# A change to a kernel

A Trainium2 kernel in raw Bass. Each change is traced through the code before it is run; then its result is given, and at the end why.

## The inputs

From the reference program:

~~~python
kernel_name = 'mk_prb_d2_jaxref_r8_1374e3'
~~~

The reference program's inputs, by name, type and shape:

~~~text
L0_attn_x: float32 [32, 256, 128]
L0_attn_W_qkv: float32 [128, 384]
L0_attn_W_out: float32 [128, 128]
L0_ffn_router_w: float32 [64, 128]
L0_ffn_e_bias: float32 [64]
L0_ffn_Wg: float32 [64, 128, 64]
L0_ffn_Wu: float32 [64, 128, 64]
L0_ffn_Wd: float32 [64, 64, 128]
L0_ffn_SWg: float32 [128, 128]
L0_ffn_SWu: float32 [128, 128]
L0_ffn_SWd: float32 [128, 128]
L1_attn_Wq: float32 [128, 128]
L1_attn_bq: float32 [128]
L1_attn_Wk: float32 [128, 128]
L1_attn_bk: float32 [128]
L1_attn_Wv: float32 [128, 128]
L1_attn_bv: float32 [128]
L1_attn_Wm1: float32 [256, 128]
L1_attn_bm1: float32 [128]
L1_attn_Wm2: float32 [128, 128]
L1_attn_bm2: float32 [128]
L1_attn_Wo: float32 [256, 128]
L1_attn_bo: float32 [128]
L1_ffn_gate_w: float32 [8, 128]
L1_ffn_w1: float32 [8, 256, 128]
L1_ffn_w2: float32 [8, 128, 256]
L1_ffn_w3: float32 [8, 256, 128]
~~~

## The kernel

This version passes the check below. Parts that the changes do not touch are left out, as marked.

~~~python
from contextlib import ExitStack
import concourse.bass as bass
import numpy as np
from concourse import mybir
FP32 = mybir.dt.float32
FP32R = mybir.dt.float32r
INT32 = mybir.dt.int32
ALU = mybir.AluOpType
ACT = mybir.ActivationFunctionType
AX = mybir.AxisListType.X
P = 128
SEQ = 256
TOKENS = 32 * SEQ
CHUNK = 512
ROWS = CHUNK // P
SEQS = CHUNK // SEQ
CHUNKS = TOKENS // CHUNK
HEADS, HEAD = 16, 8
ROPE_BASE = 500000.0
EXPERTS0, FF0, GROUPS0, TOP_GROUPS0, TOP0, SCALE0 = 64, 64, 8, 4, 8, 2.5
EXPERTS1, FF1, TOP1 = 8, 256, 2
WINDOW, TOP_KEYS = 4, 8
# ... lines 23 to 26 left out
FAR = -1.0e30
CHOSEN = -5.0e29
EPS_LN, EPS_DEN, EPS_W = 1e-5, 1e-6, 1e-20
KEYS = [(0, P), (P, SEQ)]
KEYCOLS = P + SEQ
STAGES_W = 10
DOWN_PART = 11
RING = 4
LAG = 3
TILES_UNDER_XS, TILES_UNDER_XST, TILES_UNDER_WEIGHTS = 9, 15, 27
HBUFS = 4
COEF_TILES = 4
COEF_RING = 3
COEF_LOADS = PAIRS0 // COEF_TILES
TILES = CHUNKS * TILES0
SPARSE = CHUNKS - 1
SPARE1 = EXPERTS1 - 1
BLOCKS1 = TOP1 * SPARSE + SPARE1
REGION = SPARSE * CHUNK
SLOTS = EXPERTS1 * REGION + SPARE1 * CHUNK
SPARSE_UNITS = BLOCKS1 * HALVES1
UNITS1 = SPARSE_UNITS + PARTS1
STEPS = TILES + UNITS1 + 8
ROW1 = P + 2
COMBINE = UNITS1 - 3
COMBINED = STEPS - TILES - COMBINE
KEY0 = 1 << 17
BUFS1 = 5
XPLACES = 8
XBUFS = 3
YRING = 7
SPLITS = TILES0 + PARTS1
ATTENTION0 = [(1, "keys0"), (2, "values0"), (2, "k_rope"), (5, "q"), (6, "q_cos"), (6, "q_swap"), (7, "q_sin"), (8, "q_min"),
              (12, "feat_exp"), (13, "q_feat"), (14, "k_feat"), (16, "kvsum"), (17, "kvmask"), (19, "num0"), (20, "num1"), (20, "mix0"),
              (24, "mix1"), (26, "mixT")]
FINISH0 = [(3, "yT"), (4, "y_add")]
ROUTE0 = [(0, "stats0"), (2, "norm0"), (4, "xT0"), (5, "x_lo0"), (8, "logit0"), (10, "score_exp"), (12, "sigmoid0"), (14, "sigmoid1"),
          (18, "choice"), (18, "pair4"), (19, "pair2"), (20, "pair1"), (21, "gtop"), (22, "gstrike"), (23, "groups"), (24, "top8"),
          (25, "strike"), (26, "weigh"), (28, "coefT")]
ROUTE0_SECOND = [(at + 2 if at < 10 else at + 1 if at < 14 else at, what) for at, what in ROUTE0]
ROUTE1 = [(5, "stats1"), (7, "norm1"), (8, "xT1"), (9, "x_lo1"), (10, "vl0"), (10, "vl1"), (11, "top1"), (12, "gate_exp"), (23, "softmax"), (30, "select"),
          (31, "prefix"), (39, "rank"), (40, "key"), (41, "first2"), (42, "slot"), (43, "send0"), (45, "send1"), (47, "send2"), (48, "send3"),
          (49, "send4"), (51, "send5"), (53, "send6"), (54, "send7")]
ROUTE1_LAST = [(5, "stats1"), (7, "norm1"), (8, "xT1"), (9, "x_lo1"), (10, "vl0"), (10, "vl1"), (11, "top1"), (12, "gate_exp"), (14, "softmax"), (15, "select"),
               (16, "prefix"), (17, "rank"), (18, "key"), (19, "first2"), (20, "slot"), (20, "table"), (21, "send0"), (21, "send1"), (22, "send2"), (22, "send3"),
               (23, "send4"), (23, "send5"), (24, "send6"), (24, "send7")]
ROUTE1_DENSE = [(5, "stats1"), (7, "norm1"), (8, "xT1"), (9, "x_lo1"), (10, "vl0"), (10, "vl1"), (11, "top1"), (12, "gate_exp"), (23, "softmax"), (28, "select"),
                (30, "gates"), (33, "gatesT")]
ATTENTION1 = [(10, "q1"), (11, "v1"), (12, "s0"), (13, "s0_mask"), (13, "s1"), (14, "s1_mask"), (15, "top"), (16, "strike0"), (17, "strike1"),
              (18, "attend_exp"), (21, "sum0"), (22, "sum1"), (23, "p0"), (23, "near"), (24, "p1"), (24, "self"), (25, "add1"), (26, "hear1"), (26, "mixa"),
              (26, "add2"), (27, "hear2"), (27, "mixa_add"), (27, "add3"), (28, "hear3"), (28, "add4"), (29, "hear4"), (32, "mixl"), (32, "mixl_add")]
ATTENTION1_UNITS = [(at if what == "v1" else at + 2, what) for at, what in ATTENTION1]
PREP1 = [(28, "w1"), (29, "fold"), (30, "fold_lo"), (31, "zero")]
FIRST_ROWS = [(-5, "xsT", 0), (-4, "xs_lo", 0), (-3, "xsT", 1), (-2, "xs_lo", 1)]
PROLOGUE = ["stats0", "norm0", "split", "split", "xT0", "split", "x_lo0", "split", "logit0", "split", "score_exp", "split", "gate0", "gate1",
            "sigmoid0", "sigmoid1", "choice", "pair4", "pair2", "pair1", "gtop", "gstrike", "groups", "top8", "strike", "weigh", "keys0",
            "coefT", "up0", "up1", "values0", "split", "split", "k_rope", "q", "q_cos", "split", "q_swap", "split"]
TILES_FIRST = 2
SPLITS_BEFORE = PROLOGUE.count("split")
SPLITS_FROM = 4
SPLITS_BEHIND = [[g - SPLITS_FROM + SPLITS_BEFORE] * (SPLITS_FROM <= g < TILES0 + SPLITS_FROM - SPLITS_BEFORE) +
                 [TILES0 + g // 2] * (g % 2 == 0 and g < 2 * PARTS1) for g in range(TILES0)]
SPLIT_ORDER = list(range(SPLITS_BEFORE)) + [part for parts in SPLITS_BEHIND for part in parts]
EARLY0 = [(1, "q_sin"), (1, "q_min"), (5, "feat_exp"), (7, "q_feat"), (8, "k_feat"), (10, "kvsum"), (11, "kvmask"), (12, "num0"), (13, "num1"), (13, "mix0"),
          (14, "mix1"), (16, "mixT")]
TAKES = {"xT0": "x_lo0", "logit0": "score_exp", "coefT": "coefT", "keys0": "keys0", "values0": "values0",
         "q": "q_cos", "q_swap": "q_sin", "kvsum": "kvmask", "num0": "mix0", "num1": "mix1", "mixT": "mixT", "yT": "y_add", "fold": "fold_lo",
         "xT1": "x_lo1", "vl0": "v1", "vl1": "v1", "rank": "key", "q1": "q1", "s0": "s0_mask", "s1": "s1_mask", "p0": "p0",
         "p1": "p1", "near": "near", "self": "add4", "mixa": "mixa_add", "mixl": "mixl_add", "xsT": "xs_lo", "ysT": "ys",
         "gatesT": "gatesT"}
def make_plan():
    plan = [[] for _ in range(STEPS)]
    prologue = []
    n = 0
    for what in PROLOGUE:
        if what == "split":
            prologue.append((what, n))
            n += 1
        else:
            prologue.append((what, 0))
    for g in range(TILES):
        c, j = divmod(g, TILES0)
        steps = [(FINISH0, c - 1)] if c > 0 else []
        steps += [(ATTENTION0 if c > 0 else EARLY0, c)]
        steps += [(ROUTE0 if c > 0 else ROUTE0_SECOND, c + 1)] if c + 1 < CHUNKS else []
        steps += [(ROUTE1 if c < SPARSE else ROUTE1_LAST, c - 1), (ATTENTION1, c - 1)] if c > 0 else [(PREP1, 0)]
        plan[g] += [(what, c - 2) for at, what in ROUTE1 if at == j + TILES0 and c > 1]
        plan[g] += [(what, key) for table, key in steps for at, what in table if at == j]
        if c == 0:
            plan[g] += [("split", SPLIT_ORDER.index(part)) for part in SPLITS_BEHIND[j]]
    for at, what, key in FIRST_ROWS:
        plan[TILES + at].append((what, key))
    for u, steps in enumerate(plan[TILES:]):
        t, f = divmod(u, HALVES1)
        if f == 0 and 3 <= t < BLOCKS1 + 3:
            steps += [("ys", t - 3)] + [(f"put{r}", t - 3) for r in range(ROWS)]
        if t + 2 < BLOCKS1:
            steps.append(("xs_lo" if f else "xsT", t + 2))
        if f == 1 and 2 <= t < BLOCKS1 + 2:
            steps.append(("ysT", t - 2))
        steps += [(what, CHUNKS - 1) for table in (FINISH0, ROUTE1_DENSE, ATTENTION1_UNITS) for at, what in table if at == u]
        steps += [("combine", c) for c in range(COMBINED) if u == COMBINE + c]
        steps += [(what, BLOCKS1) for at, what in ((3, "ysT"), (4, "last")) if u == UNITS1 - 1 + at]
    used, count, held, free = {}, [0, 0, 0], {}, [0, 1, 2]
    for g, steps in enumerate([prologue] + plan):
        for what, key in steps:
# ... lines 133 to 140 left out
def build_program(nc, x, ffn_w, att0_w, att0_f, att0_c, e_bias, att1_w, att1_f, att1_b, att1_c, common_c, out):
    ctx = ExitStack()
    with ctx:
        def sb(name, shape, dtype=FP32, within=ctx):
            return within.enter_context(nc.sbuf_tensor(name, [P] + list(shape), dtype))
        def sem(name):
            return ctx.enter_context(nc.semaphore(name))
        def dram(name, shape, dtype=FP32):
            return nc.dram_tensor(name, tuple(shape), dtype, kind="Internal").ap()
        slots_x = dram("slots_x", [SLOTS, ROW1])
        y_kept = dram("y_kept", [TOP1 * TOKENS + BLOCKS1 * CHUNK, P])
        x1_kept = dram("x1_kept", [CHUNKS, P, CHUNK])
        coef_kept = dram("coef_kept", [CHUNKS, EXPERTS0, CHUNK])
# ... lines 154 to 167 left out
        k_low = mix_a
        common = sb("common", [3 * P + 8 + 16 + 64 + BLOCKS1 + ROWS])
        ident, neg_before, neg_ones = common[:, 0:P], common[:, P:2 * P], common[:, 2 * P:3 * P]
        region0, steps16, upto8, numbers, row_of = (common[:, 3 * P + a:3 * P + b] for a, b in (
            (0, 8), (8, 24), (24, 88), (88, 88 + BLOCKS1), (88 + BLOCKS1, 88 + BLOCKS1 + ROWS)))
        w_out = sb("w_out", [P])
        stats = sb("stats", [2, ROWS, 6])
# ... lines 175 to 199 left out
        g_top = sb("g_top", [ROWS, 8])
        g_four = sb("g_four", [ROWS, 8])
        g_m = sb("g_m", [ROWS, GROUPS0])
        best0 = sb("best0", [ROWS, 8])
        wsum0 = sb("wsum0", [ROWS])
        causal = sb("causal", [KEYCOLS])
        w1 = sb("w1", [2, 3 * P], FP32R)
        w_vl = sb("w_vl", [P + EXPERTS1 + 2])
        w_local = sb("w_local", [P])
        b1 = sb("b1", [6])
        b_q, b_k, b_v, b_m1, b_m2, b_o = (b1[:, n:n + 1] for n in range(6))
        b_qk, b_qb = b_q, b_k
        q_key_bias = sb("q_key_bias", [ROWS])
        best1 = sb("best1", [ROWS, 8])
        top_neg = sb("top_neg", [ROWS])
        psum1 = sb("psum1", [ROWS])
        gate = sb("gate", [ROWS, EXPERTS1])
        gtop = sb("gtop", [ROWS, 8])
        gtwo = sb("gtwo", [ROWS, 8])
        gleft = sb("gleft", [ROWS, EXPERTS1])
        gsel = sb("gsel", [ROWS + 1, EXPERTS1])
        gsum = sb("gsum", [ROWS])
        gbefore = sb("gbefore", [ROWS + 1, EXPERTS1])
        left = sb("left", [EXPERTS1])
        gkey = sb("gkey", [ROWS, EXPERTS1])
        gkeys = sb("gkeys", [ROWS, 8])
        gmatch = sb("gmatch", [ROWS, TOP1, EXPERTS1])
        gw = sb("gw", [ROWS, TOP1])
        slot_of = sb("slot_of", [ROWS, TOP1], INT32)
        counted = sb("counted", [EXPERTS1, 16])
        tiles_e = sb("tiles_e", [EXPERTS1])
        upto = sb("upto", [EXPERTS1, EXPERTS1])
        ends = sb("ends", [EXPERTS1])
        past = sb("past", [BLOCKS1, EXPERTS1])
        expert_of = sb("expert_of", [BLOCKS1])
        begins = sb("begins", [BLOCKS1])
        y_to = sb("y_to", [XPLACES, ROWS], INT32)
        y_past = sb("y_past", [ROWS])
        y_row = sb("y_row", [XPLACES, ROWS])
        block_row = sb("block_row", [BLOCKS1], INT32)
        block_w = sb("block_w", [BLOCKS1], INT32)
        early = ExitStack()
        w_raw = sb("w_raw", [STAGES_W, 2, P], within=early)
        w_split = sb("w_split", [2, 2, 2, P], FP32R, within=early)
        raw1 = sb("raw1", [4 * P + EXPERTS1], within=early)
        f1 = sb("f1", [4 * P], within=early)
        w_m2T, w_ol, w_og, w_kT = (f1[:, n * P:(n + 1) * P] for n in range(4))
        early.close()
        qT = sb("qT", [CHUNK])
        kT = sb("kT", [CHUNK])
        v1 = sb("v1", [CHUNK])
        scores = sb("scores", [SEQS, KEYCOLS])
        rest = sb("rest", [SEQS, KEYCOLS])
        near = sb("near", [SEQS, WINDOW + SEQ])
        msg = sb("msg", [3, CHUNK])
        ffn0 = ExitStack()
        w_gu = sb("w_gu", [TILES0, 2, 2, P], FP32R, within=ffn0)
        w_dn = sb("w_dn", [TILES0, P], within=ffn0)
        ffn0.close()
        at_rows = ExitStack()
        xs = sb("xs", [XPLACES, ROWS, ROW1], within=at_rows)
        xsT = sb("xsT", [XBUFS, 2, CHUNK], FP32R, within=at_rows)
        at_rows.close()
        y_back = sb("y_back", [XPLACES * ROWS * ROW1 + XBUFS * 2 * CHUNK])[:, 0:YRING * TOP1 * CHUNK].rearrange("p (b k n) -> p b k n", b=YRING, k=TOP1)
        w_block = sb("w_block", [BUFS1, HALVES1, 2, 2, P], FP32R)
        w_down = sb("w_down", [BUFS1, HALVES1, P])
        ys = sb("ys", [BUFS1, ROWS, P])
        x1_back = sb("x1_back", [SPARSE - 6, CHUNK])
        raw0 = silu_h[:, :, :].rearrange("p a b -> p (a b)")[:, 0:2 * P]
        def bank(name):
            return ctx.enter_context(nc.psum_tensor(name, [P, CHUNK], FP32))
        ps_gate = [bank("ps_gate0"), bank("ps_gate1")]
        ps_up = [bank("ps_up0"), bank("ps_up1")]
# ... lines 273 to 281 left out
        sent = [sem("sent0"), sem("sent1")]
        wb_in, wd_in = ([sem(f"{n}{b}") for b in range(BUFS1)] for n in ("wb_in", "wd_in"))
        xs_in, landed = ([sem(f"{n}{b}") for b in range(XPLACES)] for n in ("xs_in", "landed"))
        y_in = [sem(f"y_in{n}") for n in range(YRING)]
        pe_gate, pe_up, pe_down, pe_mix = (sem(n) for n in ("pe_gate", "pe_up", "pe_down", "pe_mix"))
# ... lines 287 to 305 left out
        dve_add, act_msg, pool_heard = (sem(n) for n in ("dve_add", "act_msg", "pool_heard"))
        act_xshi, dve_y_row, pool_y_to, dve_out, dve_last = (sem(n) for n in ("act_xshi", "dve_y_row", "pool_y_to", "dve_out", "dve_last"))
        dve_own = sem("dve_own")
        prologue, plan, used = make_plan()
        def done(what, key):
            b, n = used[what, key]
            return side_done[b], n + 1
        def read(what, key):
            b, n = used[what, key]
            return side_read[b], n + 1
        def wait_bank(eng, what, key):
            b, n = used[what, key]
            if n > 0:
                eng.wait_ge(side_read[b], n)
            return ps_side[b]
        def side_bank(what, key):
            return ps_side[used[what, key][0]]
        def f32(ap):
            return ap.bitcast(FP32)
        def seqs(ap):
            return ap.rearrange("p (s t) -> p s t", s=SEQS)
        def sent_all(eng, c):
            eng.wait_ge(sent[c % 2], 16 * TOP1 * ROWS * (c // 2 + 1))
        def x1_at(c):
            if c < SPARSE - 6:
                return x1_back[:, c]
            if c < SPARSE - 2:
                return coef_b[:, 2, c - SPARSE + 6]
            return (kf, qf)[c - SPARSE + 2][:, :]
        def pair(s):
            return range(2 * s, 2 * s + 2)
        def by_row(ap):
            return ap.rearrange("p (r e) -> p r e", r=ROWS)
        def flat(ap):
            return ap.rearrange("p r d -> p (r d)")
        def tile_of(g):
            return divmod(g, TILES0)
        def scaled_before(g):
            if g >= TILES:
                return CHUNKS * PAIRS0 + max(g - TILES - SPARSE_UNITS, 0)
            c, j = tile_of(g)
            return c * PAIRS0 + j
        def dense(g):
            return TILES + SPARSE_UNITS <= g < TILES + UNITS1
        def scaled(g):
            return dense(g) or g < TILES and g % TILES0 < PAIRS0
# ... lines 352 to 357 left out
        def sync(eng):
            def load_weights(n):
                eng.dma_start(w_raw[:, n % STAGES_W], ffn_w[SPLIT_ORDER[n], :, 0:2 * P].rearrange("p (k d) -> p k d", k=2)).then_inc(w_in[n % STAGES_W], 16)
            def load_x(c):
                eng.dma_start(xres[:, c % RING], x_rows[c]).then_inc(x_in[c % RING], 16)
            def clear(c):
                if c == 0:
                    eng.wait_ge(pool_clear, 2)
                    eng.dma_start(slots_x[EXPERTS1 * REGION:].rearrange("(p m r) d -> p m (r d)", p=P, m=SPARE1),
                                  flat(empty).unsqueeze(1).to_broadcast([P, SPARE1, ROWS * ROW1])).then_inc(zero_out, 16)
                rows = slots_x[0:EXPERTS1 * REGION].rearrange("(e c p r) d -> c p e (r d)", e=EXPERTS1, c=SPARSE, p=P)[c]
                eng.wait_ge(zero_out, 16 * (c + 1))
                eng.dma_start(rows, flat(empty).unsqueeze(1).to_broadcast([P, EXPERTS1, ROWS * ROW1])).then_inc(zero_out, 16)
# ... lines 371 to 379 left out
            def load_down(n):
                these = slice(n * DOWN_PART, (n + 1) * DOWN_PART)
                eng.dma_start(w_dn[:, these], ffn_w[these, :, 2 * P:].rearrange("n p d -> p n d")).then_inc(w_dn_in[n], 16)
            def load_rest(n):
                if n == 1:
# ... lines 385 to 400 left out
            def keep_coef(c):
                eng.wait_ge(*read("coefT", c))
                eng.dma_start(coef_kept[c], coefT[0:EXPERTS0, :]).then_inc(coef_out, 16)
                eng.wait_ge(coef_out, 16 * (c + 1))
            def load_coef_tile(k):
                rows = coef_kept[0].rearrange("(t h) n -> h t n", h=2)
                for h in range(2):
                    eng.dma_start(coef_b[h * FF0:(h + 1) * FF0, 0, k], rows[h, k].partition_broadcast(FF0)).then_inc(coef_first[k], 16)
# ... lines 409 to 431 left out
            def keep_x1(c):
                eng.wait_ge(*read("mixl", c))
                eng.dma_start(x1_kept[c], flat(xres[:, c % RING])).then_inc(x1_out, 16)
            def load_x1(c):
                eng.dma_start(x1_at(c), x1_kept[c]).then_inc(x1_in, 16)
            def load_y(c):
                if c >= YRING:
                    eng.wait_ge(dve_out, c - YRING + 1)
                eng.dma_start(y_back[:, c % YRING], y_rows[c]).then_inc(y_in[c % YRING], 16)
            def store_out(c):
                eng.wait_ge(dve_out, c + 1)
                eng.dma_start(out_rows[c], x1_at(c).rearrange("p (r d) -> p r d", r=ROWS)).then_inc(stored, 16)
# ... lines 444 to 471 left out
            for t in range(BLOCKS1 + EXPERTS1 - BUFS1):
# ... lines 473 to 484 left out
                if t == 20:
                    eng.wait_ge(gates_out, 16)
                    for q in range(2):
                        eng.dma_start(coef_b[:, q], gates_kept[q * COEF_TILES:(q + 1) * COEF_TILES].partition_broadcast(P)).then_inc(gates_in, 16)
            eng.wait_ge(pe_up, TILES + SPARSE_UNITS)
            for b in range(XPLACES):
                eng.wait_ge(landed[b], 16 * ROWS * len(range(b, BLOCKS1, XPLACES)))
            for c in range(YRING):
                load_y(c)
# ... lines 494 to 501 left out
        def load_coef(eng, c, k):
            q = c * COEF_LOADS + k
            if q >= COEF_RING:
                eng.wait_ge(dve_h, COEF_TILES * (q - COEF_RING + 1))
            rows = coef_kept[c].rearrange("(t h) n -> h t n", h=2)
            for h in range(2):
                eng.dma_start(coef_b[h * FF0:(h + 1) * FF0, q % COEF_RING],
                              rows[h, k * COEF_TILES:(k + 1) * COEF_TILES].partition_broadcast(FF0)).then_inc(coef_in[q % COEF_RING], 16)
        def load_rows(eng, t):
            if t >= XPLACES:
                eng.wait_ge(*read("ysT", t - XPLACES))
            row = eng.value_load(block_row[0:1, t:t + 1], min_val=0, max_val=SLOTS - CHUNK)
            eng.dma_start(flat(xs[:, t % XPLACES]), slots_x[bass.ds(row, CHUNK)].rearrange("(p r) d -> p (r d)", p=P)).then_inc(xs_in[t % XPLACES], 16)
        def load_weights1(eng, t):
            if t >= BUFS1:
                eng.wait_ge(pe_down, TILES + HALVES1 * (t - BUFS1 + 1))
            if t < BLOCKS1:
                part = eng.value_load(block_w[0:1, t:t + 1], min_val=0, max_val=PARTS1 - HALVES1)
                mine = bass.ds(part, HALVES1)
            else:
                mine = slice(HALVES1 * (t - BLOCKS1), HALVES1 * (t - BLOCKS1 + 1))
            eng.dma_start(f32(w_block[:, t % BUFS1]).rearrange("p h a b d -> p h (a b d)"),
                          w_kept[mine].rearrange("h p d -> p h d")).then_inc(wb_in[t % BUFS1], 16)
            eng.dma_start(w_down[:, t % BUFS1], ffn1_w[mine, :, 2 * P:].rearrange("h p d -> p h d")).then_inc(wd_in[t % BUFS1], 16)
        def tensor(eng):
            def mm3(dst, w, m, start=True, stop=True):
                eng.matmul(dst, w[0], m[0], start=start, stop=False)
                eng.matmul(dst, w[1], m[0], start=False, stop=False)
                return eng.matmul(dst, w[0], m[1], start=False, stop=stop)
            def halves(key):
                return xnT[:, key % 2, 0], xnT[:, key % 2, 1]
            def halves1():
                return xnT1[:, 0], xnT1[:, 1]
            def w0_part(lo, hi):
                return w0[:, 0, lo:hi], w0[:, 1, lo:hi]
            def w1_part(n):
                return w1[:, 0, n * P:(n + 1) * P], w1[:, 1, n * P:(n + 1) * P]
            def transposes(ps, rows, n=ROWS):
                for r in range(n):
                    ins = eng.transpose(ps[:, r * P:(r + 1) * P], rows[:, r * P:(r + 1) * P], ident)
                return ins
            def first_products(g):
                c, j = tile_of(g)
                gu = w_gu[:, j]
                eng.wait_ge(*read("xT0", c))
                if c == 0:
                    eng.wait_ge(pool_wlo, SPLIT_ORDER.index(j) + 1)
                if g >= 2:
                    eng.wait_ge(act_silu, g - 1)
                mm3(ps_gate[g % 2][:, :], (gu[:, 0, 0], gu[:, 0, 1]), halves(c)).then_inc(pe_gate)
                if g >= 2:
                    eng.wait_ge(dve_h1, g - 1)
                mm3(ps_up[g % 2][:, :], (gu[:, 1, 0], gu[:, 1, 1]), halves(c)).then_inc(pe_up)
            def h_ready(g):
                if scaled(g):
                    eng.wait_ge(dve_h, scaled_before(g) + 1)
                else:
                    eng.wait_ge(dve_h1, g + 1)
# ... lines 560 to 572 left out
            def first_of_unit(u):
# ... lines 574 to 579 left out
                else:
                    xt = xsT[:, t % XBUFS, 0], xsT[:, t % XBUFS, 1]
                    eng.wait_ge(*read("xsT", t))
                eng.wait_ge(wb_in[t % BUFS1], 16 * (t // BUFS1 + 1))
                eng.wait_ge(act_silu, g - 1)
                mm3(ps_gate[g % 2][:, :], (w[:, 0, 0], w[:, 0, 1]), xt).then_inc(pe_gate)
                eng.wait_ge(dve_h1, g - 1)
                mm3(ps_up[g % 2][:, :], (w[:, 1, 0], w[:, 1, 1]), xt).then_inc(pe_up)
            def last_of_unit(u):
                g = TILES + u
                t, f = divmod(u, HALVES1)
                h_ready(g)
                eng.wait_ge(wd_in[t % BUFS1], 16 * (t // BUFS1 + 1))
                first, last = (u == SPARSE_UNITS, u == UNITS1 - 1) if dense(g) else (f == 0, f == HALVES1 - 1)
                if first:
                    eng.wait_ge(act_y, CHUNKS + t)
                eng.matmul(ps_y[:, :], w_down[:, t % BUFS1, f], silu_h[:, g % HBUFS], start=first, stop=last).then_inc(pe_down)
            def step(what, key):
                if what in ("gate0", "gate1"):
# ... lines 599 to 685 left out
                elif what in ("s0", "s1"):
                    s = int(what[1])
                    eng.wait_ge(*read("q1", key))
                    eng.wait_ge(act_keys, key + 1)
                    for n, (at, width) in enumerate(KEYS):
# ... lines 691 to 701 left out
                elif what == "mixa":
                    eng.wait_ge(*read("vl0", key))
                    eng.wait_ge(*read("vl1", key))
                    eng.wait_ge(*read("p0", key))
                    eng.wait_ge(*read("p1", key))
                    for r, v, (s, k) in MIX1:
                        ins = eng.matmul(ps[:, r * P:(r + 1) * P], scores[:, s, k * P:(k + 1) * P], v1[:, v * P:(v + 1) * P],
# ... lines 709 to 715 left out
                elif what == "xsT":
                    eng.wait_ge(xs_in[key % XPLACES], 16 * (key // XPLACES + 1))
                    for r in range(ROWS):
                        ins = eng.transpose(ps[:, r * P:(r + 1) * P], xs[:, key % XPLACES, r, 0:P], ident)
# ... lines 720 to 741 left out
        def vector(eng):
            own = [0]
            def keep(ins):
                own[0] += 1
                ins.then_inc(dve_own)
            def wait_own():
                eng.wait_ge(dve_own, own[0])
# ... lines 749 to 761 left out
            def times_up(g):
                s = g % HBUFS
                eng.wait_ge(act_silu, g + 1)
                eng.wait_ge(pe_up, g + 1)
                eng.tensor_tensor(silu_h[:, s], ps_up[g % 2][:, :], silu_h[:, s], ALU.mult).then_inc(dve_h1)
            def layer_stats(layer, c):
                for r in range(ROWS):
                    ins = eng.bn_stats(stats[:, layer, r], xres[:, c % RING, r])
                keep(ins)
                wait_own()
                for r in range(ROWS):
                    ins = eng.bn_aggr(mean_var[:, layer, r], stats[:, layer, r])
                keep(ins)
                wait_own()
                eng.tensor_scalar(rstd[:, layer], mean_var[:, layer, :, 1], EPS_LN, None, ALU.add)
                eng.tensor_scalar(shift[:, layer], mean_var[:, layer, :, 0], -1.0, None, ALU.mult).then_inc(dve_var[layer])
            def step(what, key):
                c = key
# ... lines 780 to 952 left out
                elif what == "select":
# ... lines 954 to 963 left out
                    wait_own()
                    eng.tensor_scalar(gsel[:, 0:ROWS], gleft[:, :, :], CHOSEN, None, ALU.is_le).then_inc(dve_sel)
                elif what == "key":
                    ranks = side_bank("rank", c)[:, 0:ROWS * EXPERTS1].rearrange("p (r e) -> p r e", r=ROWS)
# ... lines 968 to 1009 left out
                elif what in ("s0_mask", "s1_mask"):
# ... lines 1011 to 1016 left out
                    if c > 0:
                        eng.wait_ge(*done("mixa", c - 1))
                    eng.wait_ge(dve_logit1, SEQS * (c + 1))
                    for r, (of, at, wd) in enumerate(place):
# ... lines 1021 to 1024 left out
                elif what == "top":
                    eng.wait_ge(*read("s0", c))
                    eng.wait_ge(*read("s1", c))
                    for r, (s, at, wd) in enumerate(place):
                        ins = eng.max(best1[:, r], scores[:, s, at:at + wd])
# ... lines 1030 to 1039 left out
                elif what in ("sum0", "sum1"):
# ... lines 1041 to 1045 left out
                    ins.then_inc(dve_sum)
                elif what in ("add1", "add2", "add3", "add4"):
                    k = int(what[3])
                    slot = 0 if k == 1 else 1 + k % 2
                    if k == 1:
                        eng.wait_ge(*done("self", c))
                        eng.wait_ge(*read("near", c))
                        if c > 0:
                            eng.wait_ge(*done("mixl", c - 1))
                    elif k == 4:
                        eng.wait_ge(pool_heard, 3 * c + 1)
                    elif c > 0:
                        eng.wait_ge(pool_heard, 3 * c)
                    ins = eng.tensor_tensor(seqs(msg[:, slot]), seqs(side_bank("self", c)[:, :]), near[:, :, WINDOW - k:WINDOW - k + SEQ], ALU.add)
                    ins.then_inc(read("self", c)[0] if k == WINDOW else dve_add)
                elif what == "mixa_add":
                    ps = side_bank("mixa", c)
                    eng.wait_ge(dve_sum, SEQS * (c + 1))
                    keep(eng.reciprocal(psum1[:, :], psum1[:, :]))
                    eng.wait_ge(*done("mixa", c))
                    wait_own()
                    for r in range(ROWS):
                        ins = eng.scalar_tensor_tensor(xres[:, c % RING, r], ps[:, r * P:(r + 1) * P], psum1[:, r:r + 1], xres[:, c % RING, r],
                                                       ALU.mult, ALU.add)
                    ins.then_inc(read("mixa", c)[0])
                elif what == "mixl_add":
                    eng.wait_ge(*done("mixl", c))
                    eng.wait_ge(*read("mixa", c))
                    eng.tensor_tensor(flat(xres[:, c % RING]), side_bank("mixl", c)[:, :], flat(xres[:, c % RING]), ALU.add).then_inc(read("mixl", c)[0])
                elif what == "table":
                    by_block = [P, BLOCKS1, EXPERTS1]
                    eng.wait_ge(*read("rank", SPARSE - 1))
                    keep(eng.tensor_tensor(left[:, :], region0, left[:, :], ALU.subtract))
# ... lines 1079 to 1082 left out
                    keep(eng.tensor_reduce(tiles_e[:, :], counted[:, :, :], axis=AX, op=ALU.add))
                    wait_own()
                    keep(eng.tensor_tensor(upto[:, :, :], tiles_e[:, :].unsqueeze(1).to_broadcast([P, EXPERTS1, EXPERTS1]),
                                           upto8.rearrange("p (e f) -> p e f", e=EXPERTS1), ALU.mult))
                    wait_own()
                    keep(eng.tensor_reduce(ends[:, :], upto[:, :, :], axis=AX, op=ALU.add))
                    wait_own()
                    keep(eng.tensor_tensor(past[:, :, :], numbers.unsqueeze(2).to_broadcast(by_block), ends[:, :].unsqueeze(1).to_broadcast(by_block), ALU.is_ge))
                    wait_own()
                    keep(eng.tensor_reduce(expert_of[:, :], past[:, :, :], axis=AX, op=ALU.add))
                    wait_own()
                    keep(eng.tensor_tensor(past[:, :, :], past[:, :, :], tiles_e[:, :].unsqueeze(1).to_broadcast(by_block), ALU.mult))
                    wait_own()
                    keep(eng.tensor_reduce(begins[:, :], past[:, :, :], axis=AX, op=ALU.add))
                    eng.tensor_scalar(block_w[:, :], expert_of[:, :], float(EXPERTS1 - 1), float(HALVES1), ALU.min, ALU.mult)
                    wait_own()
                    keep(eng.tensor_tensor(begins[:, :], numbers, begins[:, :], ALU.subtract))
                    wait_own()
                    keep(eng.scalar_tensor_tensor(begins[:, :], expert_of[:, :], float(REGION // CHUNK), begins[:, :], ALU.mult, ALU.add))
                    wait_own()
                    eng.tensor_scalar(block_row[:, :], begins[:, :], float(CHUNK), None, ALU.mult).then_inc(dve_table)
                elif what == "combine":
                    combine(c)
                elif what == "last":
                    eng.wait_ge(*done("ysT", key))
                    eng.wait_ge(*read("mixl", CHUNKS - 1))
                    mine = flat(xres[:, (CHUNKS - 1) % RING])
                    eng.tensor_tensor(mine, side_bank("ysT", key)[:, :], mine, ALU.add).then_inc(dve_last)
                elif what == "xs_lo":
                    eng.wait_ge(act_xshi, key + 1)
                    eng.tensor_tensor(xsT[:, key % XBUFS, 1], side_bank("xsT", key)[:, :], f32(xsT[:, key % XBUFS, 0]), ALU.subtract).then_inc(
                        read("xsT", key)[0])
                    eng.wait_ge(xs_in[key % XPLACES], 16 * (key // XPLACES + 1))
                    if key > 0:
                        eng.wait_ge(dve_y_row, key)
                    if key >= XPLACES:
                        eng.wait_ge(pool_y_to, (key - XPLACES) // 2 + 1)
                    to = xs[:, key % XPLACES, :, P + 1]
                    keep(eng.tensor_scalar(y_past[:, :], to, float(TOP1 * TOKENS), float(key * CHUNK), ALU.is_ge, ALU.mult))
                    wait_own()
                    eng.tensor_tensor(y_row[:, key % XPLACES], to, y_past[:, :], ALU.add).then_inc(dve_y_row)
                elif what == "ys":
                    eng.wait_ge(*done("ysT", key))
                    if key >= BUFS1:
                        eng.wait_ge(landed[(key - BUFS1) % XPLACES], 16 * ROWS * ((key - BUFS1) // XPLACES + 1))
                    eng.tensor_tensor(ys[:, key % BUFS1], side_bank("ysT", key)[:, :].rearrange("p (r d) -> p r d", r=ROWS),
                                      xs[:, key % XPLACES, :, P].unsqueeze(2).to_broadcast([P, ROWS, P]), ALU.mult).then_inc(read("ysT", key)[0])
            def combine(c):
                if c == 0:
                    eng.wait_ge(x1_in, 16 * SPARSE)
                eng.wait_ge(y_in[c % YRING], 16 * (c // YRING + 1))
                keep(eng.tensor_tensor(x1_at(c), y_back[:, c % YRING, 0], x1_at(c), ALU.add))
                wait_own()
                eng.tensor_tensor(x1_at(c), y_back[:, c % YRING, 1], x1_at(c), ALU.add).then_inc(dve_out)
            eng.memset(minus_half[:, :], -0.5)
            eng.memset(g_four[:, :, :], -FAR)
            eng.memset(gtwo[:, :, :], -FAR)
            eng.memset(gsel[:, :, :], 0.0)
            eng.memset(v0[:, :, P:], 1.0).then_inc(dve_const)
            for n, (what, key) in enumerate(prologue):
                step(what, key)
                if n == 0:
                    eng.wait_ge(act_w0, 1)
                    eng.tensor_tensor(w0[:, 1], raw0, f32(w0[:, 0]), ALU.subtract).then_inc(dve_w0)
            for g in range(STEPS):
                if g >= 1:
                    times_coef(g - 1)
                if TILES_FIRST <= g < TILES + UNITS1:
                    times_up(g)
                for what, key in plan[g]:
                    step(what, key)
            for c in range(COMBINED, SPARSE):
                combine(c)
        def scalar(eng):
            def silu(g):
                s = g % HBUFS
                if g >= HBUFS:
                    eng.wait_ge(pe_down, g - HBUFS + 1)
                else:
                    eng.wait_ge(dve_w0, 1)
                eng.wait_ge(pe_gate, g + 1)
                eng.activation(silu_h[:, s], ps_gate[g % 2][:, :], ACT.Silu).then_inc(act_silu)
            def y_out(c):
                if c > 0:
                    eng.wait_ge(*done("yT", c - 1))
                eng.wait_ge(pe_down, (c + 1) * TILES0)
                eng.copy(yT[:, :], ps_y[:, :]).then_inc(act_y)
            def ys_out_of_bank(t):
                eng.wait_ge(*(done("ysT", t - 1) if t > 0 else done("yT", CHUNKS - 1)))
                eng.wait_ge(pe_down, TILES + (HALVES1 * (t + 1) if t < BLOCKS1 else UNITS1))
                eng.activation(yT[:, :], ps_y[:, :], ACT.Identity, bias=b_o).then_inc(act_y)
            def layer_norm(layer, c):
                rows = rows0[:, :].rearrange("p (r d) -> p r d", r=ROWS) if layer == 0 else rows1[:, c % 2, :, 0:P]
                eng.wait_ge(pool_rstd[layer], 2 * (c + 1))
                for r in range(ROWS):
                    ins = eng.activation(rows[:, r], xres[:, c % RING, r], ACT.Identity, bias=shift[:, layer, r:r + 1],
                                         scale=rstd[:, layer, r:r + 1])
                ins.then_inc(act_norm[layer])
            def step(what, key):
# ... lines 1182 to 1184 left out
                elif what == "split":
# ... lines 1186 to 1189 left out
                    if part < TILES0:
                        eng.copy(w_gu[:, part, :, 0], raw).then_inc(act_whi)
                    else:
                        k = part - TILES0
                        if k >= 2:
# ... lines 1195 to 1214 left out
                elif what == "xT1":
# ... lines 1216 to 1223 left out
                    else:
                        eng.wait_ge(*done("s1", c - 1))
                    eng.copy(kT[:, :], side_bank("xT1", c)[:, :]).then_inc(act_keys)
                elif what == "score_exp":
# ... lines 1228 to 1270 left out
                elif what == "q1":
                    eng.wait_ge(*done("q1", c))
                    if c == 0:
                        eng.wait_ge(*read("fold", 0))
                    eng.activation(qT[:, :], side_bank("q1", c)[:, :], ACT.Identity, bias=b_qk).then_inc(read("q1", c)[0])
                elif what == "attend_exp":
                    eng.wait_ge(dve_strike1, SEQS * (c + 1))
# ... lines 1278 to 1281 left out
                elif what == "v1":
                    eng.wait_ge(dve_logit1, SEQS * (c + 1))
                    if c > 0:
                        eng.wait_ge(*done("mixa", c - 1))
                    for s in range(SEQS):
                        values = side_bank(f"vl{s}", c)[:, 0:2 * (P + EXPERTS1 + 2)].rearrange("p (r n) -> p r n", r=2)[:, :, 0:P]
                        eng.wait_ge(*done(f"vl{s}", c))
                        eng.copy(v1[:, s * SEQ:(s + 1) * SEQ].rearrange("p (r d) -> p r d", r=2), values).then_inc(read(f"vl{s}", c)[0])
                elif what in ("p0", "p1"):
                    eng.wait_ge(*done(what, c))
                    eng.copy(scores[:, int(what[1])], side_bank(what, c)[:, 0:KEYCOLS]).then_inc(read(what, c)[0])
                elif what == "near":
                    eng.wait_ge(*done("near", c))
                    eng.wait_ge(pool_zero, 1)
                    eng.copy(near[:, :, WINDOW:], seqs(side_bank("near", c)[:, :])).then_inc(read("near", c)[0])
                elif what in ("hear1", "hear2", "hear3", "hear4"):
                    k = int(what[4])
# ... lines 1299 to 1316 left out
            for g in range(STEPS):
                u = g - LAG - TILES
                if 0 <= g - LAG < TILES and (g - LAG + 1) % TILES0 == 0:
                    y_out((g - LAG + 1) // TILES0 - 1)
                if TILES_FIRST <= g < TILES + UNITS1:
                    silu(g)
                if 0 <= u < SPARSE_UNITS and u % HALVES1 == HALVES1 - 1:
                    ys_out_of_bank(u // HALVES1)
                elif u == UNITS1 - 1:
                    ys_out_of_bank(BLOCKS1)
                for what, key in plan[g]:
                    step(what, key)
        def gpsimd(eng):
            def step(what, key, g=0):
                c = key
                if what == "split":
# ... lines 1333 to 1335 left out
                    if SPLIT_ORDER[n] < TILES0:
                        gu = w_gu[:, SPLIT_ORDER[n]]
                        eng.tensor_tensor(gu[:, :, 1], raw, f32(gu[:, :, 0]), ALU.subtract).then_inc(pool_wlo)
                    else:
                        part = w_split[:, (SPLIT_ORDER[n] - TILES0) % 2]
                        eng.tensor_tensor(part[:, :, 1], raw, f32(part[:, :, 0]), ALU.subtract).then_inc(pool_wlo)
                elif what in ("stats0", "stats1"):
                    layer = int(what[5])
                    if layer == 0 and c == 0:
                        eng.wait_ge(dve_const, 1)
                    eng.wait_ge(dve_var[layer], c + 1)
                    eng.tensor_tensor(rstd[:, layer], rstd[:, layer], minus_half[:, :], ALU.pow).then_inc(pool_rstd[layer])
                    eng.wait_ge(pool_rstd[layer], 2 * c + 1)
                    eng.tensor_tensor(shift[:, layer], shift[:, layer], rstd[:, layer], ALU.mult).then_inc(pool_rstd[layer])
                elif what == "k_rope":
                    eng.wait_ge(*read("keys0", c))
                    eng.tensor_tensor(kf[:, :], kf[:, :], tmp0[:, :], ALU.add).then_inc(pool_krope)
                elif what == "q_swap":
                    eng.wait_ge(pool_krope, c + 1)
                    if c > 0:
                        eng.wait_ge(pe_mix, c)
                    eng.tensor_scalar(k_low[:, :], kf[:, :], 0.0, None, ALU.min).then_inc(pool_kmin)
                elif what == "q_sin":
                    eng.wait_ge(*read("q", c))
                    eng.wait_ge(*read("q_swap", c))
                    eng.tensor_tensor(qf[:, :], qf[:, :], tmp0[:, :], ALU.add).then_inc(pool_qrope)
                elif what == "q_min":
                    eng.wait_ge(pool_qrope, c + 1)
                    eng.tensor_scalar(tmp0[:, :], qf[:, :], 0.0, None, ALU.min).then_inc(pool_qmin)
                elif what == "q_feat":
                    eng.wait_ge(act_qrelu, c + 1)
                    eng.tensor_tensor(qf[:, :], qf[:, :], tmp0[:, :], ALU.add).then_inc(pool_qfeat)
                elif what == "prefix":
                    eng.wait_ge(dve_sel, c + 1)
                    if c > 0:
                        eng.wait_ge(*done("rank", c - 1))
                    else:
                        eng.memset(gbefore[:, 0], 0.0).then_inc(pool_before)
                    if c > 0:
                        eng.sem_inc(pool_before, 1)
                    for r in range(ROWS):
                        if r == 0:
                            eng.tensor_copy(gbefore[:, 1], gsel[:, 0]).then_inc(pool_before)
                        else:
                            eng.wait_ge(pool_before, (ROWS + 1) * c + r + 1)
                            eng.tensor_tensor(gbefore[:, r + 1], gbefore[:, r], gsel[:, r], ALU.add).then_inc(pool_before)
                elif what.startswith("put"):
                    r = int(what[3])
                    if r == 0 and c % 2 == 0:
                        n = min(2, BLOCKS1 - c)
                        eng.wait_ge(dve_y_row, c + n)
                        these = slice(c % XPLACES, c % XPLACES + n)
                        eng.tensor_copy(y_to[:, these], y_row[:, these]).then_inc(pool_y_to)
                        eng.wait_ge(pool_y_to, c // 2 + 1)
                    if r == 0:
                        eng.wait_ge(*read("ysT", c))
                    eng.indirect_dma_start(y_kept, bass.IndirectOffsetOnAxis(y_to[:, c % XPLACES, r:r + 1], 0), ys[:, c % BUFS1, r], None).then_inc(landed[c % XPLACES], 16)
                elif what == "zero":
                    eng.wait_ge(*done("fold", 0))
                    for k in range(2):
                        eng.wait_ge(w_kept_out[k], 16 * PARTS1 // 2)
                    eng.memset(near[:, :, 0:WINDOW], 0.0).then_inc(pool_zero)
                elif what.startswith("send"):
                    k, r = divmod(int(what[4]), ROWS)
                    if r == 0:
                        eng.wait_ge(dve_gw, c + 1)
                        eng.wait_ge(act_norm[1], c + 1)
                        if k > 0:
                            eng.wait_ge(sent[c % 2], 16 * ROWS * (TOP1 * (c // 2) + k))
                        eng.tensor_copy(rows1[:, c % 2, :, P], gw[:, :, k])
                        eng.tensor_scalar(rows1[:, c % 2, :, P + 1], row_of, float(k * TOKENS + c * CHUNK), None, ALU.add).then_inc(pool_mark)
                        eng.wait_ge(dve_slot, c + 1)
                        eng.wait_ge(zero_out, 16 * (c + 2))
                        eng.wait_ge(pool_mark, TOP1 * c + k + 1)
                    eng.wait_ge(pe_gate, g + 1)
                    eng.indirect_dma_start(slots_x, bass.IndirectOffsetOnAxis(slot_of[:, r, k:k + 1], 0), rows1[:, c % 2, r], None).then_inc(sent[c % 2], 16)
                elif what in ("hear2", "hear3", "hear4"):
                    k = int(what[4])
                    eng.wait_ge(act_msg, WINDOW * c + k)
                    if k > 2:
                        eng.wait_ge(pool_heard, 3 * c + k - 2)
                    eng.tensor_tensor(msg[:, 0], msg[:, 0], msg[:, 1 + k % 2], ALU.add).then_inc(pool_heard)
            eng.memset(empty[:, :, :], 0.0).then_inc(pool_clear)
            for n, (what, key) in enumerate(prologue):
                step(what, key)
                if n == 0:
                    eng.wait_ge(common_in, 16)
                    eng.wait_ge(pool_clear, 1)
                    eng.tensor_scalar(empty[:, :, P + 1], row_of, float(TOP1 * TOKENS), None, ALU.add).then_inc(pool_clear)
            for g in range(STEPS):
                for what, key in plan[g]:
                    step(what, key, g)
        block = ctx.enter_context(nc.Block())
        @block.sync
        def _(eng):
            sync(eng)
        @block.tensor
        def _(eng):
            tensor(eng)
        @block.vector
        def _(eng):
            vector(eng)
        @block.scalar
        def _(eng):
            scalar(eng)
        @block.gpsimd
        def _(eng):
            gpsimd(eng)
def shape_constants():
    ident = np.eye(P, dtype=np.float32)
    neg_before = -(np.arange(P)[:, None] < np.arange(P)[None, :]).astype(np.float32)
    neg_ones = -np.ones((P, P), np.float32)
    region0 = KEY0 - REGION * np.arange(EXPERTS1)
    steps16 = CHUNK * np.arange(16)
    upto8 = (np.arange(EXPERTS1)[None, :] <= np.arange(EXPERTS1)[:, None]).reshape(-1)
    small = np.concatenate([region0, steps16, upto8, np.arange(BLOCKS1)]).astype(np.float32)
    common = np.concatenate([ident, neg_before, neg_ones, np.broadcast_to(small, (P, small.size)),
                             ROWS * np.arange(P)[:, None] + np.arange(ROWS)[None, :]], 1)
    head = np.arange(P) // HEAD
    same_head = (head[:, None] == head[None, :]).astype(np.float32)
    inv_freq = (np.float32(1.0) / np.float32(ROPE_BASE) ** (np.arange(0, HEAD, 2, dtype=np.float32) / np.float32(HEAD))).astype(np.float32)
    freqs = np.arange(SEQ, dtype=np.float32)[:, None] * inv_freq[None, :]
    angle = np.tile(np.concatenate([freqs, freqs], 1), (1, HEADS))
    cos, sin = np.cos(angle), np.sin(angle)
    sign = np.where(np.arange(P) % HEAD < HEAD // 2, -1.0, 1.0).astype(np.float32)
    sin = sin * sign[None, :]
    scale = np.float32(HEAD ** -0.5)
    by_row = lambda t: t.reshape(2, P, P).transpose(1, 0, 2).reshape(P, SEQ)
    att0 = np.concatenate([same_head, cos.T * scale, sin.T * scale, by_row(cos), by_row(sin),
                           (head[:, None] == np.arange(HEADS)[None, :]).astype(np.float32)], 1)
    tri = np.where(np.arange(P)[None, :] > np.arange(P)[:, None], FAR, 0.0)
    att1 = np.concatenate([tri, np.zeros((P, P)), tri], 1)
    return tuple(np.ascontiguousarray(t.astype(np.float32)) for t in (common, att0, att1))
def kernel(**inputs):
# ... lines 1470 to 1475 left out
    def paired(w):
        return w.reshape(pairs, 2, P, FF0).transpose(0, 2, 1, 3).reshape(pairs, P, P)
    tiles0 = cat([paired(a["L0_ffn_Wg"]), paired(a["L0_ffn_Wu"]), a["L0_ffn_Wd"].reshape(pairs, P, P)], 2)
    shared = cat([a["L0_ffn_SWg"], a["L0_ffn_SWu"], a["L0_ffn_SWd"]], 1)[None]
    def halves(w):
        return w.reshape(PARTS1, P, P).transpose(0, 2, 1)
# ... lines 1482 to 1498 left out
    args = [nc.dram_tensor(f"in_{k}", v.shape, mybir.dt.from_np(v.dtype), kind="ExternalInput").ap() for k, v in arrays.items()]
    out = nc.dram_tensor("out", (TOKENS, P), FP32, kind="ExternalOutput").ap()
# ... lines 1501 to 1504 left out
~~~

## The check

Each version is built for the chip and then run in the instruction-level simulator with its race detector on. The run must end, and the outputs must be finite and agree with the reference within bounds. A version can fail by a data race, a semaphore race, a deadlock, NaN or inf, wrong values, a read of memory that it has not written, or a refusal by the build. The simulator fills memory that was never written with NaN and refuses most reads of bytes that still belong to an earlier tile.

## Change 1, to the kernel above

~~~diff
--- before.py
+++ after.py
@@ -75,7 +75,10 @@
 ATTENTION1 = [(10, "q1"), (11, "v1"), (12, "s0"), (13, "s0_mask"), (13, "s1"), (14, "s1_mask"), (15, "top"), (16, "strike0"), (17, "strike1"),
               (18, "attend_exp"), (21, "sum0"), (22, "sum1"), (23, "p0"), (23, "near"), (24, "p1"), (24, "self"), (25, "add1"), (26, "hear1"), (26, "mixa"),
               (26, "add2"), (27, "hear2"), (27, "mixa_add"), (27, "add3"), (28, "hear3"), (28, "add4"), (29, "hear4"), (32, "mixl"), (32, "mixl_add")]
-ATTENTION1_UNITS = [(at if what == "v1" else at + 2, what) for at, what in ATTENTION1]
+ATTENTION1_UNITS = [(11, "v1")] + [(SPARSE_UNITS + at, what) for at, what in (
+    (3, "q1"), (3, "near"), (4, "s0"), (5, "s0_mask"), (5, "s1"), (5, "self"), (6, "s1_mask"), (6, "add1"), (7, "top"), (7, "hear1"), (8, "strike0"),
+    (8, "add2"), (8, "hear2"), (9, "strike1"), (9, "add3"), (9, "hear3"), (10, "attend_exp"), (10, "add4"), (10, "hear4"), (11, "sum0"), (11, "sum1"),
+    (12, "p0"), (12, "p1"), (13, "mixa"), (14, "mixl"), (14, "mixa_add"), (15, "mixl_add"))]
 PREP1 = [(28, "w1"), (29, "fold"), (30, "fold_lo"), (31, "zero")]
 FIRST_ROWS = [(-5, "xsT", 0), (-4, "xs_lo", 0), (-3, "xsT", 1), (-2, "xs_lo", 1)]
 PROLOGUE = ["stats0", "norm0", "split", "split", "xT0", "split", "x_lo0", "split", "logit0", "split", "score_exp", "split", "gate0", "gate1",
@@ -1116,7 +1119,7 @@
                     if key > 0:
                         eng.wait_ge(dve_y_row, key)
                     if key >= XPLACES:
-                        eng.wait_ge(pool_y_to, (key - XPLACES) // 2 + 1)
+                        eng.wait_ge(pool_y_to, (key - XPLACES) // 4 + 1)
                     to = xs[:, key % XPLACES, :, P + 1]
                     keep(eng.tensor_scalar(y_past[:, :], to, float(TOP1 * TOKENS), float(key * CHUNK), ALU.is_ge, ALU.mult))
                     wait_own()
@@ -1381,12 +1384,12 @@
                             eng.tensor_tensor(gbefore[:, r + 1], gbefore[:, r], gsel[:, r], ALU.add).then_inc(pool_before)
                 elif what.startswith("put"):
                     r = int(what[3])
-                    if r == 0 and c % 2 == 0:
-                        n = min(2, BLOCKS1 - c)
+                    if r == 0 and c % 4 == 0:
+                        n = min(4, BLOCKS1 - c)
                         eng.wait_ge(dve_y_row, c + n)
                         these = slice(c % XPLACES, c % XPLACES + n)
                         eng.tensor_copy(y_to[:, these], y_row[:, these]).then_inc(pool_y_to)
-                        eng.wait_ge(pool_y_to, c // 2 + 1)
+                        eng.wait_ge(pool_y_to, c // 4 + 1)
                     if r == 0:
                         eng.wait_ge(*read("ysT", c))
                     eng.indirect_dma_start(y_kept, bass.IndirectOffsetOnAxis(y_to[:, c % XPLACES, r:r + 1], 0), ys[:, c % BUFS1, r], None).then_inc(landed[c % XPLACES], 16)
~~~

### Trace

1. Hunks in order.
 - `ATTENTION1_UNITS`: `v1` stays at unit 11. The rest of chunk 15's layer-1 attention moves to units `SPARSE_UNITS + 3` to `+ 15`. This touches the side banks, `qT`, `kT`, `scores`, `rest`, `near`, `msg` and `xres[:, 3]`.
 - `xs_lo`: the wait on `pool_y_to` becomes `(key - XPLACES) // 4 + 1`. It guards `y_row`.
 - `put`: the copy `y_row` to `y_to` covers four blocks instead of two. It waits for `dve_y_row >= c + 4` and then for `pool_y_to >= c // 4 + 1`.

2. Constants. `SPARSE` is 15 and `BLOCKS1 = 2*15 + 7 = 37`. With `HALVES1` 2, `SPARSE_UNITS` is 74, `UNITS1` is 90, `COMBINE` is 87 and `COMBINED` is 11. Moved attention occupies units 77 to 89. `SPARSE_UNITS` is defined above the table, and every moved name is present once.

3. Do three side banks suffice? `ysT 36` is produced at 77, where `q1` and `near` are taken by their own names. `ys 36` frees its bank at 78 before `s0`. At 79, `s0_mask` frees, then `s1` and `self` take two. `s1_mask` frees one at 80, and `self` holds until `add4` at 84. `p0` and `p1` at 86 free themselves. `mixa` (87) and `mixl` (88) overlap, then `mixa_add` (88) and `mixl_add` (89) release. At most two of these are held beyond a transient third. The allocator is partly left out, but no printed demand exceeds three.

4. Does the new order deadlock? `s0` waits for `read("q1")`, one unit earlier. `add1` at 80 waits for `done("self")` from 79 and `read("near")` from 77. `hear1` is at 81, `add2` then `hear2` at 82, and `add3` then `hear3` at 83. `add4` at 84 needs `pool_heard >= 3*c + 1`, given by `hear2` at 82. `attend_exp` at 84 follows `strike1` at 83, `sum0` and `sum1` follow at 85, and `p0`/`p1` at 86 precede `mixa` at 87. No printed wait looks forward.

5. Could `combine(0)` at 87 block `mixa_add` at 88 forever? It needs `y_in[0]`. The sync engine issues that after `pe_up >= TILES + 74` and after all `landed` counts; the last puts are at 78. If sync issues the late weight loads, the last needs `pe_down >= TILES + 80`, reached before PE unit 87. Neither needs `mixa_add`. Part of `sync` is left out; the printed waits form no cycle.

6. Do the late readers still find their data? `kT` and `v1` have no later writer than chunk 15. `y_back` overlays `xs` and `xsT`, while `qT`, `scores`, `rest`, `near` and `msg` are separate allocations. `last` at 93 waits for `read("mixl", CHUNKS - 1)`, so the later `mixl_add` is covered.

7. `y_row` counts. The copy for c=0 (unit 6) needs `dve_y_row >= 4`; `xs_lo 3` is at unit 3. For c=8 (unit 22) it needs 12; `xs_lo 11` is at unit 19, and waits only for `pool_y_to >= 1`. Key 12 at unit 21 overwrites place 4 and waits for 2, the copy at c=4 (unit 14). At the end c=36 gives `n = 1`, waiting for 37. Slices begin at 0 or 4 and never cross 8. `y_row` is protected and the counts make progress.

8. `y_to` is the other side of the copy. Each `put` indirect DMA reads `y_to[:, c % XPLACES, r:r + 1]` and signals only `landed[c % XPLACES]`. Which earlier DMAs are known complete when the copy overwrites their offsets? `ys key` waits for `landed` of block `key - 5`. The last Pool wait before the copy at c that carries this is put c-1's `eng.wait_ge(*read("ysT", c))`, with block c-1. It proves blocks up to c-6 landed.

9. Old version: the copy at c overwrites places last used by c-8 and c-7. Both are within c-6, so it was ordered with one block to spare. New version: it overwrites c-8, c-7, c-6 and c-5. At c=8, `y_to[:, 0:4]` is written over offsets of blocks 0 to 3. Put 7 waited for `ys 7`, which proves block 2 landed. Block 3 is proved only by `ys 8`, and the Pool waits for that after the copy.

10. Does `dve_y_row >= 12` prove block 3? It comes from `xs_lo 11` at unit 19. The latest `ys` before that on DVE is `ys 6` at unit 18, which proves block 1. `xs_in[3]` for block 11 depends on `load_rows(11)`, whose wait is `read("ysT", 3)`: that says `ys 3` was produced, not sent. `pool_y_to` counts copies only. No printed path closes this.

11. Does Pool issue order close it? The Trainium skill's GPSIMD reference warns that consecutive Pool instructions are not a barrier between Q7 cores. Its DMA page says a pair of Q7 cores builds the software descriptors and that the completion semaphore is the ordering an author has. The offsets span all partitions, while the copy is split over eight cores. So program order proves no finished offset read. In time the gap is large, puts of block 3 at unit 12 and the copy at unit 22, so values would likely be right. If the offset read counts as done at issue, the checker would stay quiet, and the Trainium skill does not say when that read ends.

12. Can `landed` counts be confused? Block c+8 reuses the semaphore only after put c+8 passes `read("ysT", c + 8)`, which follows the `ys c+5` wait. That holds.

13. Weighing. The attention move, the banks and `y_row` hold on the printed lines. The one open access is the four-place write of `y_to`, first met at c=8 against the offset reads of block 3, then at each later full batch. It is an unordered write after read in SBUF, so a data race is forecast, with real doubt over how the offset read is accounted.

Verdict before the run: it fails with a data race (chance of passing: 44 in 100).

### Result

The version failed with a data race.

~~~text
RaceCondition: Single-core race (core 0)
WRITE(y_to) without proper synchronization with prior op READ(y_to) that updates landed3 to 16, but this WRITE only waited on landed3 >= 0.
Prior Instruction I-24100 :  PL DMACopy out=[dt.float32@y_kept_set:[[128, 35328], [1, 128]]] in=[dt.float32@ys_set+1536:[[2560, 128], [1, 128]], dt.int32@y_to_set+12:[[32, 128], [1, 1]], R[Pool_last_index_24098]] queue=qPoolDynamic mode=Copy oob_is_err=True cce_op=AluOpType.bypass single_packet=False ant_dge_precooked=False  update:S[landed3]+=16
Current Instruction I-24166 :  PL TensorCopy wait:S[dve_y_row]>=12 out=[dt.int32@y_to_set:[[32, 128], [1, 16]]] in=[dt.float32@y_row_set:[[32, 128], [1, 16]]]  update:S[pool_y_to]++1
~~~

## Trying a fix

Step 9 found it: the copy at c=8 writes `y_to[:, 0:4]` while block 3's put, signalling `landed3`, still owns offset column 3; the wait on `read("ysT", 8)` follows the copy. Moving that wait ahead brings in `ys 8`'s `landed` wait, with no new count.

~~~diff
--- before.py
+++ after.py
@@ -1385,4 +1385,6 @@
                 elif what.startswith("put"):
                     r = int(what[3])
+                    if r == 0:
+                        eng.wait_ge(*read("ysT", c))
                     if r == 0 and c % 4 == 0:
                         n = min(4, BLOCKS1 - c)
@@ -1391,6 +1393,4 @@
                         eng.tensor_copy(y_to[:, these], y_row[:, these]).then_inc(pool_y_to)
                         eng.wait_ge(pool_y_to, c // 4 + 1)
-                    if r == 0:
-                        eng.wait_ge(*read("ysT", c))
                     eng.indirect_dma_start(y_kept, bass.IndirectOffsetOnAxis(y_to[:, c % XPLACES, r:r + 1], 0), ys[:, c % BUFS1, r], None).then_inc(landed[c % XPLACES], 16)
                 elif what == "zero":
~~~

`ys c` proves block c-5 landed, and earlier `ys` steps prove c-8 to c-6, so all four overwritten places are free. `ys c` does not wait for the copy at c, and `xs_lo 16`, the first to need that of c=8, comes at unit 29, so no cycle appears. No count or space changes. The risk is the moved attention of chunk 15, which the first fault may have kept from being checked and whose waits are partly left out. Chance of passing: 83 in 100.

The patched version passed the check.

The run confirms that `ys c`'s `landed` wait, now ahead of the copy, closes the hazard and that no second fault lay behind it in the check; the patched version was not run on a chip. It cures the fault and keeps the four-place batch and the attention move. It gives up the overlap of each batch's copy with `ys c`, also at c = 0, 4 and 36, where the old order was enough. No other printed place needs mending.

## Why change 1 failed

The rule, borne out by the check, is that an indirect DMA's offset read lasts until its completion increment is proven to have landed, here by a wait. Before the change, the two-place copy at c overwrote only blocks c-8 and c-7, both inside what put c-1 had proven.

No run here shows whether a chip would be harmed, but the Trainium skill's DMA page makes the completion semaphore the ordering an author has.

The trace in hindsight. The forecast before the first run was right, by the right cause. Steps 8 and 9 decided it, and step 10 rightly closed the detour through `dve_y_row >= 12`.

Steps 3 and 5 rested partly on left-out lines of `make_plan` and `sync`; the patched version keeps the attention move, and its pass settles those doubts for the check. Step 11's "values would likely be right" is a guess that no run tested. The first result settles its other doubt: the checker does not count the offset read as done at issue.

To carry over. When copies into an offset ring are batched wider, recount which indirect DMAs the issuing engine has proven landed before the copy, since the checker holds their offset reads open until completion is proven; the batch must not reach past that block.
